# A change to a kernel

A Trainium2 kernel in raw Bass. Each change is traced through the code before it is run; then its result is given, and at the end why.

## The inputs

The reference program's inputs, by name, type and shape:

~~~text
x: float32 [32, 128, 128]
ctx_1024: float32 [32, 128, 128]
mask_1x1xSxS2_ik0: int32 [1, 1, 128, 128]
L0_attn_Wq: float32 [128, 128]
L0_attn_bq: float32 [128]
L0_attn_Wk: float32 [32, 128]
L0_attn_bk: float32 [32]
L0_attn_Wv: float32 [32, 128]
L0_attn_bv: float32 [32]
L0_attn_Wo: float32 [128, 128]
L0_attn_bo: float32 [128]
L0_xattn_w_q: float32 [128, 128]
L0_xattn_b_q: float32 [128]
L0_xattn_w_k: float32 [128, 128]
L0_xattn_b_k: float32 [128]
L0_xattn_w_v: float32 [128, 128]
L0_xattn_b_v: float32 [128]
L0_xattn_w_o: float32 [128, 128]
L0_xattn_b_o: float32 [128]
L0_ffn_sg_w: float32 [256, 128]
L0_ffn_su_w: float32 [256, 128]
L0_ffn_sd_w: float32 [128, 256]
L0_ffn_router_w: float32 [8, 128]
L0_ffn_routing_bias: float32 [8]
L0_ffn_wg: float32 [8, 256, 128]
L0_ffn_wu: float32 [8, 256, 128]
L0_ffn_wd: float32 [8, 128, 256]
L1_attn_Wq: float32 [1024, 128]
L1_attn_Wk: float32 [1024, 128]
L1_attn_Wv: float32 [1024, 128]
L1_attn_Wo: float32 [128, 1024]
L1_attn_rel_bias: float32 [32, 16]
L1_xattn_Wq: float32 [128, 128]
L1_xattn_bq: float32 [128]
L1_xattn_Wk: float32 [128, 128]
L1_xattn_bk: float32 [128]
L1_xattn_Wv: float32 [128, 128]
L1_xattn_bv: float32 [128]
L1_xattn_Wo: float32 [128, 128]
L1_xattn_bo: float32 [128]
L1_ffn_router_w: float32 [128, 8]
L1_ffn_w1: float32 [8, 128, 128]
L1_ffn_w2: float32 [8, 128, 128]
L1_ffn_shared_gate_up: float32 [128, 256]
L1_ffn_shared_down: float32 [128, 128]
L1_ffn_shared_gate_w: float32 [128, 1]
~~~

## The kernel

This version passes the check below. Parts that the changes do not touch are left out, as marked.

~~~python
from contextlib import ExitStack
from dataclasses import dataclass
from typing import Callable
import numpy as np
import concourse.bass as bass
from concourse import mybir
ALU = mybir.AluOpType
ACT = mybir.ActivationFunctionType
AX = mybir.AxisListType
F32 = mybir.dt.float32
F32R = mybir.dt.float32r
BF16 = mybir.dt.bfloat16
I32 = mybir.dt.int32
B, S, D = 32, 128, 128
H, HD = 16, 8
G = 2
NG = B // G
GT = G * S
RING = 4
PAIRS = 2
HU = H // PAIRS // 2
PARTS = 3
WINDOWS = ((0, PARTS), (1, PARTS), (2, PARTS))
ROWS = sum(hi - lo for lo, hi in WINDOWS) * HD
HALVES = 2
HH = H // HALVES
BASE = 64
TILE, SLOT = 32, 16
SHIFT = 2
FA, SA, LA, MA, VA = 5, 4, 3, 3, 3
EPS = 1e-5
class At:
    STEPS = G * RING
    def __init__(self, reg, k):
        self.reg, self.k = reg, k
    def batch(self, mul, add=0):
        if self.reg is None:
            return self.k * mul + add
        return self.reg * (self.STEPS * mul) + (self.k * mul + add)
    def group(self, mul, add=0):
        if self.reg is None:
            return (self.k // G) * mul + add
        return self.reg * (self.STEPS // G * mul) + ((self.k // G) * mul + add)
    def turn(self, mul, add=0, ahead=0):
        k = (self.k + ahead) // self.STEPS + add
        return mul * k if self.reg is None else self.reg * mul + mul * k
    def pair(self, mul, ahead=0, add=0):
        k = (self.k // G + ahead) // 2 + add
        return mul * k if self.reg is None else self.reg * (self.STEPS // G // 2 * mul) + mul * k
    def has(self, lo, hi):
        return self.reg is not None or lo <= self.k <= hi
def need(engine, semaphore, value):
    if isinstance(value, int) and value <= 0:
        return
    engine.wait_ge(semaphore, value)
def apart(engine, t, turns):
    if t.reg is not None:
        engine.sem_inc(turns, 1)
# ... lines 59 to 102 left out
def joined_steps(engine, lead, lead_emit, emit, first, loops, last, handed=None, ask=0):
# ... lines 104 to 125 left out
        self.lead = None
    def steps(self):
        return range(self.lead.first, self.lead.begun)
class Prepare:
    LATE = 2
    PIECES = 4
    def __init__(self, splits=(), folds=(), by_rel=None):
        self.splits, self.folds, self.by_rel = splits, folds, by_rel
    def cuts(self, n):
        at = [n * i // self.PIECES for i in range(self.PIECES + 1)]
# ... lines 136 to 146 left out
    def load(self, engine, step, of_steps, pieces, loaded):
        each = -(-len(pieces) // of_steps)
        for staging, source in pieces[step * each:(step + 1) * each]:
            engine.dma_start(staging, source).then_inc(loaded, 16)
# ... lines 151 to 154 left out
    def load_bias(self, sp, by_rel_stored, bias_loaded):
        _, by_rel_dram, bias = self.by_rel
        sp.wait_ge(by_rel_stored, 16)
        for h in range(KVH):
            sp.dma_start(bias[:, h % 2, h // 2, :], bass.AP(by_rel_dram, h * S * RELS + S - 1, [[RELS - 1, S], [1, S]])).then_inc(bias_loaded, 16)
        sp.wait_ge(bias_loaded, 16 * KVH)
    def take_hi(self, nc, act, i, early_loaded, late_loaded, hi_made):
# ... lines 162 to 166 left out
        nc.scalar.copy(hi, whole).then_inc(hi_made, 1)
    def take_lo(self, nc, pool, i, hi_made, lo_made):
        whole, hi, lo = self.split_pieces()[i]
        pool.wait_ge(hi_made, i + 1)
        nc.gpsimd.tensor_tensor(lo, whole, hi.bitcast(F32), ALU.subtract).then_inc(lo_made, 1)
# ... lines 172 to 182 left out
class Norm:
    SLOTS = 8
    def __init__(self, nc, ctx):
        def sb(label, shape):
            return ctx.enter_context(nc.sbuf_tensor(label, shape, F32))
# ... lines 188 to 199 left out
    def aggregate(self, nc, slot):
        return nc.vector.bn_aggr(self.moments[:, slot, :], self.stats[:, slot, :])
    def finish(self, nc, pool, slot, batch, n, var_ready, count, finished, step=None, moments=None, var_eps=None):
# ... lines 203 to 214 left out
    def take_stats(self, nc, x_sb, slot, batch):
        return nc.vector.bn_stats(self.stats[:, slot, :], row(x_sb, batch))
def row(x_sb, batch):
    return x_sb[:, bass.ds(batch, 1), :].rearrange("s a d -> s (a d)")
class Opening:
    PIECES = (0, 4, 8, 16, 24, 32)
    def __init__(self, nc, sem, ctx, a, x_sb, norm, ident, identb, by_rel):
        def sb(label, shape, dt=F32):
            return ctx.enter_context(nc.sbuf_tensor(f"load_{label}", shape, dt))
        self.a, self.x_sb, self.norm, self.ident, self.identb, self.by_rel = a, x_sb, norm, ident, identb, by_rel
# ... lines 225 to 230 left out
        self.ident_step, self.stats_taken, self.moments_ready = sem("ident_step"), sem("stats_taken"), sem("moments_ready")
        self.var_ready, self.rstd_ready = sem("var_ready"), sem("rstd_ready")
# ... lines 233 to 239 left out
    def load_x(self, sp, i):
        these = self.batches(i)
        part = slice(these.start, these.stop)
        sp.dma_start(self.x_sb[:, part, :], self.a["x"][part].rearrange("b s d -> s b d")).then_inc(self.x_loaded[i], 16)
# ... lines 244 to 246 left out
    def place_ones(self, engine, QK):
        engine.wait_ge(self.ones_ready, 1)
        for p in range(RING):
            for half in range(HALVES):
                at = half * BASE + ROWS
                engine.dma_start(QK[p][at:at + SHIFT, 1], self.ones[:]).then_inc(self.ones_placed, 16)
    def make_ident(self, nc, pool):
# ... lines 254 to 259 left out
        nc.gpsimd.tensor_copy(self.identb[:], ident[:]).then_inc(ident_step, 1)
        pool.wait_ge(ident_step, 3)
    def finish(self, nc, pool, i):
        these = self.batches(i)
        pool.wait_ge(self.moments_ready, i + 1)
        self.norm.finish(nc, pool, these.start, these.start, len(these), self.var_ready, i + 1, self.rstd_ready, None, self.moments, self.var_eps)
    def take_stats(self, nc, dve, i):
        dve.wait_ge(self.x_loaded[i], 16)
        for b in self.batches(i):
            last = nc.vector.bn_stats(self.stats[:, b, :], row(self.x_sb, b))
        last.then_inc(self.stats_taken, 1)
        dve.wait_ge(self.stats_taken, i + 1)
        for b in self.batches(i):
            last = nc.vector.bn_aggr(self.moments[:, b, :], self.stats[:, b, :])
        last.then_inc(self.moments_ready, 1)
# ... lines 275 to 284 left out
    def keep_table(self, nc, act, ps_rel):
        act.wait_ge(self.rel_made, 1)
        nc.scalar.copy(self.by_rel[:], ps_rel).then_inc(self.rel_ready, 1)
def head_attention(nc, sem, name, x_sb, norm, ident, identb, QK, layers, mask, scale, prepare, opening, make_lead, staging, make_follow, handed):
    with ExitStack() as ctx:
        tiles = ExitStack()
        def sb(label, shape, dt=F32):
            return tiles.enter_context(nc.sbuf_tensor(f"{name}_{label}", shape, dt))
        def psum(label, shape, dt=F32):
            return tiles.enter_context(nc.psum_tensor(f"{name}_{label}", shape, dt))
        ps_max = psum("ps_max", [S, 2, HU * S])
        ps_xv = psum("ps_xv", [D, 2, GT])
        ps_exp = psum("ps_exp", [S, 2, HU * S])
        ps_qk = psum("ps_qk", [D, 2, GT])
        ps_pv = psum("ps_pv", [S, 512])
        ps_out = psum("ps_out", [S, 4, 128])
        lead = None if make_lead is None else make_lead(tiles, ps_max, ps_exp, ps_pv, ps_out, ps_xv, ps_qk)
        NL = len(layers)
        NB_ALL, NG_ALL = NL * B, NL * NG
        kv_src = [source for _, source in layers]
        wq, wk, wv, wo = ([sb(f"w{c}{i}", [D, D]) for i in range(NL)] for c in "qkvo")
        bq, bk, bv = ([sb(f"b{c}{i}", [D, 1]) for i in range(NL)] for c in "qkv")
        bo = [sb(f"bo{i}", [S, D]) for i in range(NL)]
        xn = sb("xn", [S, G, D])
        xnT = [sb(f"xnT{p}", [D, GT]) for p in range(RING)]
        kvT = [sb(f"kvT{p}", [D, GT]) for p in range(RING)]
        qk_full = sb("qk_full", [D, 2, GT])
# ... lines 312 to 319 stand in the diff
        oT_spread = sb("oT_spread", [D, 2, S])
        o_tok = sb("o_tok", [S, H, HD])
        oT = sb("oT", [D, S])
        qk_dram = [nc.dram_tensor(f"{name}_qk_parts{p}", (2, PARTS, D, GT), BF16) for p in range(RING)]
        ps_shiftT = ps_qk[0:SHIFT * H, 0, 0:S // 2].bitcast(BF16)
        o_spread = ps_pv[:, 0:2 * S].rearrange("q (h d) -> q h d", d=SLOT)
        masked = mask is not None
# ... lines 327 to 335 left out
        turns_sp, turns_pool, turns_dve = sem("turns_sp"), sem("turns_pool"), sem("turns_dve")
        loaded, qk_loaded = [sem(f"loaded{i}") for i in range(NL)], [sem(f"qk_loaded{i}") for i in range(NL)]
        mask_step = sem("mask_step")
        moments_ready, var_ready, rstd_ready = sem("moments_ready"), sem("var_ready"), sem("rstd_ready")
        v_zeroed, v_filled = sem("v_zeroed"), sem("v_filled")
        prep_early, prep_late, prep_folds = sem("prep_early"), sem("prep_late"), sem("prep_folds")
        prep_hi, prep_lo, prep_fold = sem("prep_hi"), sem("prep_lo"), sem("prep_fold")
        by_rel_stored, bias_loaded = sem("by_rel_stored"), sem("bias_loaded")
        xn_ready = sem("xn_ready")
# ... lines 345 to 350 stand in the diff
        v_ready = sem("v_ready")
        split_step = sem("split_step")
        qk_stored = [sem.keep(f"qk_stored{p}") for p in range(2)]
# ... lines 354 to 360 stand in the diff
        shift_placed = [sem(f"shift_placed{p}") for p in range(2)]
        exp_scored = sem("exp_scored")
        exp_done = sem("exp_done")
        pv_done = sem("pv_done")
        spread_ready = sem("spread_ready")
        spread_turned = sem("spread_turned")
        recip_ready = sem("recip_ready")
        o_ready = sem("o_ready")
        oT_made = sem("oT_made")
        oT_ready = sem("oT_ready")
        y_made = sem("y_made")
        x_biased = sem("x_biased")
        x_done = sem("x_done")
        stats_taken = sem("stats_taken")
        LOADS = 4 + 3 * masked
        N_SPLIT = 4 + masked
        SPLITS = N_SPLIT + 4
        FIRST, LAST = -2 * FA - 1, NB_ALL + 2
# ... lines 379 to 382 left out
        LATE_SPLIT, FOLDS = (NB_ALL - 11, NB_ALL - 7) if NL > 1 else (WORK + 10, NB_ALL - 12)
        CLEAR = NB_ALL - CLEARS + 1
        FRONTS = {NB_ALL - 4: (-1,), NB_ALL - 3: (0, 1), NB_ALL - 2: (2, 3), NB_ALL - 1: (4,), NB_ALL: (5,), NB_ALL + 2: (6,)}
        OPEN_POOL, OPEN_DVE = {1 - 2 * FA: 3, 3 - 2 * FA: 4}, {FIRST: 2, FIRST + 1: 3, FIRST + 2: 4}
        SPLIT_PIECES = prepare.n_early()
        def normed(engine, group):
            engine.wait_ge(rstd_ready, norm.SLOTS // G + NG_ALL - NG + (group + 1) * MG // G)
        def over(engine):
            engine.wait_ge(x_done, NB_ALL)
# ... lines 392 to 394 left out
        def slot(t, ahead=0):
            return (t.k // G + ahead) % RING
        def layer_of(t, group):
            return min((t.k // G + group) // NG, NL - 1)
        def layer_at(t, batch):
            return min((t.k + batch) // B, NL - 1)
        def kv_of(t, group):
            return xnT if kv_src[layer_of(t, group)] is None else kvT
        def rows_of(half, n):
# ... lines 404 to 409 stand in the diff
            w = layers[i][0]
            for dst, src in ((wq, w["q"]), (wk, w["k"]), (bq, w["bq"]), (bk, w["bk"])):
                engine.dma_start(dst[i][:], src).then_inc(qk_loaded[i], 16)
        def load_vo_weights(engine, i):
            w = layers[i][0]
            for dst, src in ((wv, w["v"]), (wo, w["o"]), (bv, w["bv"]), (bo, w["bo"])):
                engine.dma_start(dst[i][:], src).then_inc(loaded[i], 16)
        def sp_program(sp):
            if kv_src[0] is not None:
                sp.dma_start(kvT[0][:], kv_src[0][:, 0:GT]).then_inc(kv_loaded[0], 16)
            if opening is not None:
                for i in range(len(Opening.PIECES) - 1):
                    opening.load_x(sp, i)
                opening.place_ones(sp, QK)
# ... lines 424 to 428 left out
            if masked:
                sp.dma_start(mask_in[:, 0, :], mask[0]).then_inc(loaded[0], 16)
                for r in range(2):
                    sp.dma_start(mask_in[r * BASE:(r + 1) * BASE, 1, :], mask[1][(1 - r) * BASE:(2 - r) * BASE, :]).then_inc(loaded[0], 16)
# ... lines 433 to 435 left out
            def emit(t):
                if t.has(-2 * LA, 2 * NG_ALL - 1 - 2 * LA):
                    p, half = slot(t, LA), t.k % 2
                    if half == 0:
                        if opening is not None and t.k == -2 * LA:
                            sp.wait_ge(opening.ones_placed, 16 * HALVES * RING)
                        sp.wait_ge(qk_stored[p % 2], t.pair(16, LA, 1))
                        apart(sp, t, turns_sp)
                        need(sp, exp_scored, t.batch(PAIRS))
                        apart(sp, t, turns_sp)
                    row = 0
                    for lo, hi in WINDOWS:
                        n = (hi - lo) * HD
                        source = bass.AP(qk_dram[p], half * HH * GT, [[H * GT, n], [(PARTS + lo) * D * GT, 2], [1, HH * GT]])
                        sp.dma_start(QK[p][half * BASE + row:half * BASE + row + n].rearrange("r c h t -> r c (h t)"), source).then_inc(qk_placed[p], 16)
                        row += n
                if t.has(1 - MA, NB_ALL - MA):
                    p, j = (t.k + MA - 1) // G % RING, (t.k + MA - 1) % G
# ... lines 454 to 462 stand in the diff
                    need(sp, v_made, t.group(1, FA + 2 - RING))
                    apart(sp, t, turns_sp)
                    need(sp, qk_made, t.group(1, FA + 2 - RING))
                    apart(sp, t, turns_sp)
                    sp.dma_start(kvT[p][:], kv_src[to][:, bass.ds(t.group(GT, (FA + 1 - to * NG) * GT), GT)]).then_inc(kv_loaded[p], 16)
                if t.reg is None and prepare.splits and t.k in LATE_LOAD:
# ... lines 469 to 475 left out
                if t.reg is None and t.k == NB_ALL - 2 and follow.sp_tables is not None:
# ... lines 477 to 479 left out
        def pool_program(pool):
            pool.sem_inc(rstd_ready, norm.SLOTS // G)
# ... lines 482 to 493 left out
            def split(t):
# ... lines 495 to 498 left out
                for c in range(2):
                    pool.wait_ge(qk_ready, t.group(2, FA * 2 + c + 1))
# ... lines 501 to 503 left out
                    def did(ins):
                        nonlocal a
                        a += 1
                        ins.then_inc(split_step, 1)
                        pool.wait_ge(split_step, t.group(SPLITS, FA * SPLITS + a))
# ... lines 509 to 521 left out
            def emit(t):
                even = t.k % 2 == 0
                if masked and t.reg is None and t.k == FIRST:
                    pool.wait_ge(mask_step, 8)
                if not even and t.has(1 - 2 * FA, 2 * NG_ALL - 1 - 2 * FA):
                    split(t)
                    of = layer_of(t, FA)
                    if t.k == 2 * (of * NG - FA) + 1:
                        pool.wait_ge(loaded[of], 16 * LOADS)
                    pool.wait_ge(xn_ready, t.group(1, FA + 1))
                    xg = x_sb[:, bass.ds(t.group(G, (FA - of * NG) * G), G), :]
                    nc.gpsimd.tensor_tensor(xg, xg, bo[of][:].unsqueeze(1).to_broadcast([S, G, D]), ALU.add).then_inc(x_biased, 1)
                if opening is not None and t.reg is None and t.k in OPEN_POOL:
                    opening.finish(nc, pool, OPEN_POOL[t.k])
                if even and t.has(4, NB_ALL + 2):
                    pool.wait_ge(moments_ready, t.group(1, -1))
# ... lines 538 to 553 left out
        def dve_program(dve):
# ... lines 555 to 559 left out
            def read_masks():
                nc.vector.memset(ones[:], 1.0).then_inc(mask_step, 1)
                dve.wait_ge(loaded[0], 16 * LOADS)
# ... lines 563 to 574 left out
            def normalise(t):
                need(dve, xnT_made, t.group(1, FA + 1))
                if layer_of(t, FA + 1) > 0:
                    dve.wait_ge(rstd_ready, t.group(1, FA + 2 - NG + norm.SLOTS // G))
                    apart(dve, t, turns_dve)
                elif lead is not None and t.reg is None and t.k <= 1:
                    dve.wait_ge(lead.rstd_ready, norm.SLOTS // G + (NG if t.k == 1 else t.k // G + FA + 2))
                elif opening is not None and t.reg is None and t.k < LOOPS[0][0]:
                    dve.wait_ge(opening.rstd_ready, 1 + opening.piece_of(min(t.k - FIRST + 1, B - 1) if t.k < LOOPS[0][0] - 2 else B - 1))
                for j in range(G):
                    last = norm.normalise(nc, xn[:, j, :], x_sb, t.group(G, (FA + 1 - layer_of(t, FA + 1) * NG) * G + j))
                last.then_inc(xn_ready, 1)
            def maxima(t, v):
# ... lines 588 to 636 stand in the diff
                    if t.k == NB_ALL - 1:
                        follow.dve_logits(dve)
                    if t.k == NB_ALL:
                        follow.dve_choose(dve)
                    if t.k == NB_ALL + 1:
                        follow.dve_combine(dve)
            def lead_emit(t):
# ... lines 644 to 648 left out
        def act_program(act):
# ... lines 650 to 652 left out
            def exponents(t, v):
                act.wait_ge(exp_scored, t.batch(PAIRS, v + 1))
                need(act, pv_done, t.batch(PAIRS, -PAIRS + v + 1))
                nc.scalar.activation(E[:, :, heads_of(v), :], ps_exp[:].rearrange("k a (h q) -> k a h q", h=HU), ACT.Exp,
                                     scale=scale).then_inc(exp_done, 1)
            def emit(t):
                now, nxt, prev = t.has(0, NB_ALL - 1), t.has(1 - MA, NB_ALL - MA), t.has(1, NB_ALL)
# ... lines 660 to 674 stand in the diff
                    act.wait_ge(xnT_made, t.group(1, FA + 1))
                    need(act, qk_made, t.group(1, FA + 1 - RING))
                    need(act, v_made, t.group(1, FA + 1 - RING))
# ... lines 678 to 703 stand in the diff
                    act.wait_ge(opening.rel_ready, 1)
                    prepare.spread_bias(act, by_rel_stored)
                if t.reg is None and WORK <= t.k < WORK + 16 and prepare.folds:
                    prepare.load(act, t.k - WORK, 16, prepare.sources(prepare.folds), prep_folds)
                if opening is not None and t.reg is None and t.k == FIRST + 7:
                    opening.keep_table(nc, act, ps_pv[:, 0:RELS])
                if t.reg is None and prepare.splits:
# ... lines 711 to 714 left out
                if t.reg is None:
                    if t.k == NB_ALL - 3:
# ... lines 717 to 723 left out
            follow.act(act)
        def pe_program(pe):
            if opening is not None:
                pe.wait_ge(opening.ident_step, 3)
            def count_masks():
                pe.wait_ge(mask_step, 3)
                nc.tensor.matmul(ps_xv[:, 0, 0:S], ones[:], keep[:, 1, :], start=True, stop=True).then_inc(mask_step, 1)
            def take_banks(t):
                if t.k == FIRST:
                    pe.wait_ge(lead.qk_ready, 2 * NG - 2)
                if t.k == 1 - 2 * FA:
                    pe.wait_ge(lead.qk_ready, 2 * NG)
                if t.k == -MA:
                    pe.wait_ge(lead.biased, B)
                if t.k == 0:
                    pe.wait_ge(lead.pT_ready, B)
                    pe.wait_ge(lead.v_ready, NG)
                    pe.wait_ge(lead.o_ready, B)
                if t.k == 1:
                    pe.wait_ge(lead.x_done, B)
            def scores(t, v):
                with_max, with_exp = t.has(-MA, NB_ALL - MA - 1), t.has(0, NB_ALL - 1)
                q_of, e_of = (t.k + MA) // G % RING, slot(t)
                max_of, exp_of = (slice(j * S, (j + 1) * S) for j in ((t.k + MA) % G, t.k % G))
                if with_max:
                    if v == 0:
                        pe.wait_ge(qk_placed[q_of], t.turn(96, 1, MA))
                    need(pe, max_taken, t.batch(PAIRS, MA * PAIRS + v))
                if with_exp:
                    if v == 0:
                        pe.wait_ge(shift_placed[t.k % 2], t.group(32, 32))
                    need(pe, exp_done, t.batch(PAIRS, v))
                for half in range(HALVES):
                    for r in range(2):
                        here, there = slice(r * BASE, (r + 1) * BASE), slice((1 - r) * BASE, (2 - r) * BASE)
                        if masked and with_max:
                            nc.tensor.matmul(ps_max[here, half, :].rearrange("q (h k) -> q h k", h=HU), identb[here, here],
                                             drop_q[here].unsqueeze(1).to_broadcast([BASE, HU, S]), start=True, stop=False, skip_group_check=True)
                        if masked and with_exp:
                            nc.tensor.matmul(ps_exp[there, 1 - half, :].rearrange("k (h q) -> k h q", h=HU), identb[here, here],
                                             drop_k[here].unsqueeze(1).to_broadcast([BASE, HU, S]), start=True, stop=False, skip_group_check=True)
                for half in range(HALVES):
                    for i in range(HU):
# ... lines 767 to 771 left out
                        if with_exp:
                            rows = rows_of(1 - half, ROWS + SHIFT)
                            last_exp = nc.tensor.matmul(ps_exp[:, 1 - half, i * S:(i + 1) * S], QK[e_of][rows, 1, h, exp_of], QK[e_of][rows, 0, h, exp_of],
# ... lines 775 to 779 left out
            def values(t, v, back):
                p, j = (t.k - back) // G % RING, (t.k - back) % G
                if v == 0:
                    pe.wait_ge(v_ready, t.group(1, 1))
                    need(pe, o_ready, t.batch(1, -back))
                pe.wait_ge(exp_done, t.batch(PAIRS, v + 1 - PAIRS * back))
                for half in range(HALVES):
                    for i in range(HU):
                        h = v * HU + i
                        window = (half * HH + h) * TILE + half * SLOT
                        last = nc.tensor.matmul(ps_pv[TILE * i:TILE * (i + 1), v * S:(v + 1) * S], V[p][:, j, window:window + TILE], E[:, half, h, :],
                                                start=half == 0, stop=half == 1, skip_group_check=True)
                last.then_inc(pv_done, 1)
            def transpose_x(t):
                pe.wait_ge(xn_ready, t.group(1, FA + 1))
                need(pe, v_ready, t.group(1, VA))
# ... lines 796 to 818 stand in the diff
                last.then_inc(v_made, 1)
# ... lines 820 to 836 stand in the diff
                need(pe, x_done, t.batch(1, -2))
                nc.tensor.matmul(ps_out[:, 1, :], oT[:], wo[layer_at(t, -2)][:], start=True, stop=True).then_inc(y_made, 1)
            def emit(t):
                even = t.k % 2 == 0
                now, nxt, prev = t.has(0, NB_ALL - 1), t.has(1 - MA, NB_ALL - MA), t.has(1, NB_ALL)
                front = even and t.has(-2 * FA, 2 * NG_ALL - 2 - 2 * FA)
                if lead is not None and t.reg is None:
                    take_banks(t)
                if masked and t.reg is None and t.k == FIRST:
                    count_masks()
                if masked and t.reg is None and t.k == FIRST + 1:
                    pe.wait_ge(mask_step, 8)
                scores(t, 0)
                if prev:
                    values(t, 1, 1)
# ... lines 852 to 871 stand in the diff
                    if t.k == NB_ALL - 3:
                        pe.wait_ge(max_taken, PAIRS * NB_ALL)
                        pe.wait_ge(v_ready, NG_ALL)
                    for j in FRONTS.get(t.k, ()):
                        follow.pe_front(pe, Turn(None, j))
            def lead_emit(t):
                if t.reg is None and t.k == lead.join + 2:
                    pe.wait_ge(xnT_ready, 1)
# ... lines 880 to 883 left out
KVH, WD = 4, 64
FEAT = KVH * WD
REP = H // KVH
# ... lines 887 to 908 left out
def shared_heads(nc, sem, name, x_sb, norm, ident, folded, bias, ctx, bank_scores, bank_pT_v, bank_o, bank_xy, bank_k, bank_q):
    def sb(label, shape, dt=F32, side="left"):
        return ctx.enter_context(nc.sbuf_tensor(f"{name}_{label}", shape, dt, side=side))
    wq, wk, wv, wo = folded
    xn = sb("xn", [S, G, D], side="right")
    xnT = [sb(f"xnT{p}", [D, GT], side="right") for p in range(RING)]
# ... lines 915 to 918 left out
    neg_max = [sb(f"neg_max{p}", [S, KVH]) for p in range(2)]
# ... lines 920 to 924 left out
    oT = sb("oT", [128, 2, S])
# ... lines 926 to 931 left out
    moments_ready, var_ready, rstd_ready, turns_pool = sem("moments_ready"), sem("var_ready"), sem("rstd_ready"), sem("turns_pool")
    xn_ready, xT_made, xT_ready = sem("xn_ready"), sem("xT_made"), sem("xT_ready")
    qk_made, qk_ready, v_made, v_ready = sem("qk_made"), sem("qk_ready"), sem("v_made"), sem("v_ready")
# ... lines 935 to 937 left out
    pv_done, o_ready, y_made, x_done = sem("pv_done"), sem("o_ready"), sem("y_made"), sem("x_done")
    stats_taken, turns_dve = sem("stats_taken"), sem("turns_dve")
    FG, AHEAD, BEGUN = 3, 3, 16
# ... lines 941 to 943 left out
    def pool_step(t):
        pool = nc.gpsimd
        if t.reg is None and t.k == FIRST:
            pool.sem_inc(rstd_ready, norm.SLOTS // G)
        if t.k % 2 == 1 and t.has(3, B + 1):
            pool.wait_ge(moments_ready, t.group(1, 0))
# ... lines 950 to 957 left out
    def dve_step(t):
        even = t.k % 2 == 0
# ... lines 960 to 965 left out
        if t.has(1, B):
            dve.wait_ge(y_made, t.batch(1, 0))
            xb = row(x_sb, t.batch(1, -1))
            nc.vector.tensor_tensor(xb, ps_xy[:, GT:GT + D], xb, ALU.add).then_inc(x_done, 1)
        if t.has(-AHEAD, B - 1 - AHEAD):
# ... lines 971 to 973 left out
            nc.vector.tensor_tensor(scores[p][:], ps_scores[:, :, 0:2 * S].rearrange("q r (j k) -> q r j k", j=2), bias[:], ALU.add).then_inc(biased, 1)
            dve.wait_ge(biased, t.batch(1, AHEAD + 1))
            nc.vector.tensor_reduce(neg_max[p][:], scores[p][:].rearrange("q r j k -> q (r j) k"), AX.X, ALU.max, negate=True).then_inc(max_ready, 1)
        if t.has(0, B - 1):
            dve.wait_ge(pv_done, t.batch(1, 1))
            need(dve, y_made, t.batch(1, 0))
            nc.vector.tensor_copy(oT[:], ps_o[:, 0:2, :]).then_inc(o_ready, 1)
        if not even and t.has(-2 * FG - 1, 2 * NG - 2 * FG - 3):
            normalise(t)
        if t.has(1, B):
            dve.wait_ge(x_done, t.batch(1, 0))
            apart(dve, t, turns_dve)
            norm.take_stats(nc, x_sb, (t.k - 1) % norm.SLOTS, t.batch(1, -1)).then_inc(stats_taken, 1)
        if even and t.has(2, B):
            dve.wait_ge(stats_taken, t.batch(1, 0))
            apart(dve, t, turns_dve)
            dve.wait_ge(rstd_ready, t.group(1, 0))
# ... lines 991 to 993 left out
            last.then_inc(moments_ready, 1)
    act = nc.scalar
    def act_step(t):
        now = t.has(0, B - 1)
        front = t.k % 2 == 0 and t.has(-2 * FG, 2 * NG - 2 - 2 * FG)
        if now:
            act.wait_ge(pT_made, t.batch(1, 1))
            need(act, pv_done, t.batch(1, 0))
            nc.scalar.copy(probsT[:], ps_pT[:]).then_inc(pT_ready, 1)
        if front:
# ... lines 1004 to 1006 left out
            nc.scalar.copy(xnT[par(t, 2 * FG)][:], ps_xy[:, 0:GT]).then_inc(xT_ready, 1)
# ... lines 1008 to 1013 left out
        if front:
            for i, (dst, src) in enumerate(((Q, ps_q), (K, ps_k))):
# ... lines 1016 to 1018 left out
                nc.scalar.copy(dst[par(t, 2 * FG)][:], src[:]).then_inc(qk_ready, 1)
        if t.k % 2 == 1 and t.has(-1, 2 * NG - 3):
            act.wait_ge(v_made, t.group(1, 2))
            need(act, pv_done, t.batch(1, -1))
            nc.scalar.copy(V[par(t, 1)][:], ps_v[:]).then_inc(v_ready, 1)
    pe = nc.tensor
    def pe_step(t):
        even = t.k % 2 == 0
        now = t.has(0, B - 1)
        front = even and t.has(-2 * FG, 2 * NG - 2 - 2 * FG)
# ... lines 1029 to 1034 left out
        if t.has(1, B):
            pe.wait_ge(o_ready, t.batch(1, 0))
# ... lines 1037 to 1039 left out
            last.then_inc(y_made, 1)
        if t.has(-AHEAD, B - 1 - AHEAD):
            p, b = par(t, AHEAD), (t.k + AHEAD) % G
            pe.wait_ge(qk_ready, t.group(2, 2 * ((t.k % G + AHEAD) // G) + 2))
# ... lines 1044 to 1056 left out
        if now:
# ... lines 1058 to 1065 left out
            last.then_inc(pv_done, 1)
# ... lines 1067 to 1079 left out
    def act_early(front, part):
        if part == 0:
            act.wait_ge(xT_made, front + 1)
            nc.scalar.copy(xnT[front][:], ps_k[:, 0, :]).then_inc(xT_ready, 1)
        else:
            act.wait_ge(qk_made, 2 * front + part)
            nc.scalar.copy((Q, K)[part - 1][front][:], ps_k[:]).then_inc(qk_ready, 1)
    def pe_early(front, part):
        if part == 0:
            pe.wait_ge(xn_ready, front + 1)
# ... lines 1090 to 1093 left out
        else:
            if part == 1:
                pe.wait_ge(xT_ready, front + 1)
            else:
                pe.wait_ge(qk_ready, 2 * front + 1)
# ... lines 1099 to 1103 left out
NMG = B // MG
MT = MG * S
EXP = 8
SLOTS = 16
# ... lines 1108 to 1113 left out
    def uses(self, mul, add=0):
# ... lines 1115 to 1143 left out
def experts(nc, sem, name, x_sb, norm, ident, QK, w, small, matrices, layer, out, ctx, normed, over):
# ... lines 1145 to 1153 left out
    def sb(label, shape, dt=F32, stack=ctx):
        return stack.enter_context(nc.sbuf_tensor(f"{name}_{label}", shape, dt))
# ... lines 1156 to 1173 left out
    xnT = [spare[1][:, p] for p in range(2)]
# ... lines 1175 to 1179 left out
    xn_ready, xT_made, xnT_ready, xh_ready = sem("xn_ready"), sem("xT_made"), sem("xnT_ready"), sem("xh_ready")
# ... lines 1181 to 1183 left out
    def psum(label, shape):
        return ctx.enter_context(nc.psum_tensor(f"{name}_{label}", shape, F32))
# ... lines 1186 to 1203 left out
    stats_taken, moments_ready = sem("stats_taken"), sem("moments_ready")
    var_ready, rstd_ready = sem("var_ready"), sem("rstd_ready")
    turns_dve, turns_pool = sem("turns_dve"), sem("turns_pool")
# ... lines 1207 to 1226 left out
    def buffer(t, c, group=0):
        return ((t.k + group) * C + c) % HB
    def gate_of(t, c, group=0):
# ... lines 1230 to 1232 left out
    def wait_lo(engine, t, c, group=0):
# ... lines 1234 to 1241 left out
    def sp_rest(sp):
# ... lines 1243 to 1250 left out
        def emit(t):
# ... lines 1252 to 1261 left out
            if is_last and t.has(1, NMG):
# ... lines 1263 to 1265 left out
                sp.dma_start(out[these].rearrange("b s d -> s b d"), x_sb[:, these, :]).then_inc(x_stored, 16)
# ... lines 1267 to 1380 left out
    def dve_rest(dve):
# ... lines 1382 to 1397 left out
        def make_hidden(t, c):
            row, up = chunks[c]
# ... lines 1400 to 1421 left out
        def take_lo(t, c, group=0):
# ... lines 1423 to 1427 left out
        def emit(t):
            now, prev = t.has(0, NMG - 1), t.has(1, NMG)
# ... lines 1430 to 1481 left out
    def act_rest(act):
# ... lines 1483 to 1489 left out
        def take_hi(t, c, group=0):
# ... lines 1491 to 1500 left out
        def emit(t):
            now, prev = t.has(0, NMG - 1), t.has(1, NMG)
# ... lines 1503 to 1538 left out
    def pe_rest(pe):
# ... lines 1540 to 1566 left out
        def emit(t):
            now, prev = t.has(0, NMG - 1), t.has(1, NMG)
# ... lines 1569 to 1606 left out
HALF_B = B // 2
# ... lines 1608 to 1611 left out
def sparse_experts(nc, sem, name, x_sb, norm, ident, QK, w, small, matrices, ctx, normed, over, blank, ahead):
    def sb(label, shape, dt=F32, stack=ctx):
        return stack.enter_context(nc.sbuf_tensor(f"{name}_{label}", shape, dt))
    def psum(label, shape):
        return ctx.enter_context(nc.psum_tensor(f"{name}_{label}", shape, F32))
# ... lines 1617 to 1619 left out
    xnT = [sb(f"xnT{p}", [D, MT]) for p in range(2)]
# ... lines 1621 to 1628 left out
    before, ones = sb("before", [S, S], BF16), sb("ones", [S, S], BF16)
# ... lines 1630 to 1639 left out
    slot = sb("slot", [S, 2, HALF_B])
# ... lines 1641 to 1667 left out
    xn_ready, xT_made, xnT_ready, xh_ready, xl_ready = sem("xn_ready"), sem("xT_made"), sem("xnT_ready"), sem("xh_ready"), sem("xl_ready")
# ... lines 1669 to 1676 left out
    loaded = [sem.keep(f"gathered{choice}") for choice in range(2)]
    weights_ready, weighed = sem("weights_ready"), sem("weighed")
    mixed, stats_taken, moments_ready, var_ready, rstd_ready = sem("mixed"), sem("stats_taken"), sem("moments_ready"), sem("var_ready"), sem("rstd_ready")
# ... lines 1680 to 1708 left out
    def half(h, n):
# ... lines 1710 to 1874 left out
    def dve_rest(dve):
# ... lines 1876 to 1890 left out
        def take_out(u):
            dve.wait_ge(last_done, u + 1)
            high, low = ps_y[u % 2][:, 0:D], ps_y[u % 2][:, D:2 * D]
# ... lines 1894 to 2024 left out
    def pe_rest(pe):
        over(pe)
        expert = {}
        def first_products(u):
            if routed(u):
# ... lines 2030 to 2033 left out
                high, low = (m[:, bass.ds(expert[u] * 4, 4), :].rearrange("d a f -> d (a f)") for m in (gate_up_hi, gate_up_lo))
                pe.wait_ge(rl_ready, n + 1)
                x_hi, x_lo = rh[n % 3][:], rl[n % 3][:]
            else:
                high, low = (m[:, 0:4, :].rearrange("d a f -> d (a f)") for m in (gate_up_hi, gate_up_lo))
# ... lines 2039 to 2052 left out
        def last_products(u):
# ... lines 2054 to 2058 left out
            for c in range(2):
                at = bass.ds(expert[u] * 2 + c, 1) if routed(u) else slice(c, c + 1)
# ... lines 2061 to 2107 left out
def decoder(nc, a, out):
    scale = HD ** -0.5
    with ExitStack() as ctx:
        def sb(stack, label, shape, dt=F32):
            return stack.enter_context(nc.sbuf_tensor(label, shape, dt))
        x_sb = sb(ctx, "x_sb", [S, B, D])
        norm = Norm(nc, ctx)
        ident, identb = sb(ctx, "ident", [D, D]), sb(ctx, "identb", [D, D], BF16)
        bias = sb(ctx, "bias", [S, 2, 2, S])
        QK = [sb(ctx, f"QK{p}", [D, 2, HH, GT], BF16) for p in range(RING)]
        sems, first_sems, ahead = Semaphores(nc), Semaphores(nc), Ahead()
# ... lines 2119 to 2132 left out
        def splits(staging, layer, made):
            whole = [sb(staging, f"experts{layer}_whole{i}", [128, len(CHUNKS[layer]), 128]) for i in range(Prepare.LATE)]
            if layer == 0:
                gate_up_hi, gate_up_lo, down = made
                n = (EXP + 1) * 2
                first, second = slice(0, n), slice(n, 2 * n)
# ... lines 2139 to 2154 left out
        with ExitStack() as shared:
            folded = [sb(shared, f"shared1_{c}", [D, FEAT]) for c in "qkvo"]
            with ExitStack() as first:
                made = matrices(first, 0)
                small = router_tiles(first, 0)
                with ExitStack() as staging:
                    by_rel = sb(staging, "by_rel", [D, RELS])
                    by_rel_dram = nc.dram_tensor("by_rel_dram", (KVH, S, RELS), F32)
# ... lines 2163 to 2229 left out
def layout(i):
# ... lines 2231 to 2243 left out
    def padded(*columns):
        m = np.zeros((columns[0].shape[0], SLOTS), np.float32)
        at = 0
# ... lines 2247 to 2288 left out
~~~

## The check

Each version is built for the chip and then run in the instruction-level simulator with its race detector on. The run must end, and the outputs must be finite and agree with the reference within bounds. A version can fail by a data race, a semaphore race, a deadlock, NaN or inf, wrong values, a read of memory that it has not written, or a refusal by the build. The simulator fills memory that was never written with NaN and refuses most reads of bytes that still belong to an earlier tile.

## Change 1, to the kernel above

~~~diff
--- before.py
+++ after.py
@@ -312,8 +312,7 @@
         rest = sb("rest", [D, GT])
         parts = [sb(f"parts{p}", [D, 2, PARTS, GT], BF16) for p in range(2)]
         V = [sb(f"V{p}", [S, G, H * TILE + SLOT]) for p in range(RING)]
-        neg_max = sb("neg_max", [S, HALVES, HH])
-        shift = sb("shift", [S, HALVES, SHIFT, HH], BF16)
+        neg_max = [sb(f"neg_max{p}", [S, HALVES, HH]) for p in range(2)]
         shiftT = [sb(f"shiftT{p}", [SHIFT * H, S], BF16) for p in range(2)]
         E = sb("E", [S, HALVES, HH, S])
         recip = sb("recip", [S, H])
@@ -345,6 +344,7 @@
         xnT_made = sem("xnT_made")
         xnT_ready = sem("xnT_ready")
         kv_loaded = [sem(f"kv_loaded{p}") for p in range(RING)]
+        q_made = sem("q_made")
         qk_made = sem("qk_made")
         qk_ready = sem("qk_ready")
         v_made = sem("v_made")
@@ -354,7 +354,6 @@
         qk_placed = [sem(f"qk_placed{p}") for p in range(RING)]
         max_scored = sem("max_scored")
         max_taken = sem("max_taken")
-        shift_hi = sem("shift_hi")
         shift_ready = sem("shift_ready")
         shiftT_made = sem("shiftT_made")
         shiftT_ready = sem("shiftT_ready")
@@ -404,6 +403,11 @@
             return slice(half * BASE, half * BASE + n)
         def heads_of(v):
             return slice(v * HU, (v + 1) * HU)
+        def shift_of(t, ahead):
+            return neg_max[(t.k + ahead) % 2][:].rearrange("q a h -> q (a h)").bitcast(BF16).rearrange("q (a h i) -> q a h i", a=HALVES, i=SHIFT)
+        def q_turn(t):
+            first = t.reg is None and t.k // G == -FA
+            return t.k % 2 == (1 if first and lead is not None else 0) and t.has(-2 * FA, 2 * NG_ALL - 2 - 2 * FA)
         def v_heads(tile):
             return tile[:, :, SLOT:SLOT + H * TILE].rearrange("s j (h d) -> s j h d", d=TILE)
         def load_qk_weights(engine, i):
@@ -454,9 +458,9 @@
                     turned = shiftT[(t.k + MA - 1) % 2]
                     sp.wait_ge(shiftT_ready, t.batch(1, MA))
                     apart(sp, t, turns_sp)
-                    for half in range(HALVES):
-                        at = half * BASE + ROWS
-                        sp.dma_start(QK[p][at:at + SHIFT, 0, :, j * S:j * S + S], turned[half * SHIFT * HH:(half + 1) * SHIFT * HH, :]).then_inc(shift_placed[(t.k + MA - 1) % 2], 16)
+                    for i in range(SHIFT):
+                        at = ROWS + i
+                        sp.dma_start(QK[p][at:at + BASE + 1:BASE, 0, :, j * S:j * S + S], turned[i:SHIFT * H:SHIFT, :]).then_inc(shift_placed[(t.k + MA - 1) % 2], 16)
                 to = layer_of(t, FA + 1)
                 if kv_src[to] is not None and t.k % 2 == 0 and t.has(-2 * FA, 2 * NG_ALL - 4 - 2 * FA):
                     p = slot(t, FA + 1)
@@ -588,49 +592,48 @@
                 if t.has(-MA, NB_ALL - MA - 1):
                     dve.wait_ge(max_scored, t.batch(PAIRS, MA * PAIRS + v + 1))
                     if v == 0:
-                        need(dve, shift_ready, t.batch(1, MA))
-                    nc.vector.tensor_reduce(neg_max[:, :, heads_of(v)], ps_max[:].rearrange("q a (h k) -> q a h k", h=HU),
+                        need(dve, shiftT_made, t.batch(1, MA - 1))
+                    nc.vector.tensor_reduce(neg_max[(t.k + MA) % 2][:, :, heads_of(v)], ps_max[:].rearrange("q a (h k) -> q a h k", h=HU),
                                             AX.X, ALU.max, negate=True).then_inc(max_taken, 1)
             def emit(t):
                 odd = t.k % 2 == 1
                 if masked and t.reg is None and t.k == FIRST:
                     make_drops()
                 maxima(t, 0)
-                if t.has(2, NB_ALL + 1):
-                    dve.wait_ge(y_made, t.batch(1, -1))
-                    dve.wait_ge(x_biased, t.group(1, 0))
-                    xb = row(x_sb, t.batch(1, -2 - layer_at(t, -2) * B))
-                    nc.vector.tensor_tensor(xb, ps_out[:, 1, :], xb, ALU.add).then_inc(x_done, 1)
-                    dve.wait_ge(x_done, t.batch(1, -1))
+                if t.has(3, NB_ALL + 2):
+                    dve.wait_ge(x_done, t.batch(1, -2))
                     apart(dve, t, turns_dve)
-                    norm.take_stats(nc, x_sb, (t.k - 2) % norm.SLOTS, t.batch(1, -2 - layer_at(t, -2) * B)).then_inc(stats_taken, 1)
+                    norm.take_stats(nc, x_sb, (t.k - 3) % norm.SLOTS, t.batch(1, -3 - layer_at(t, -3) * B)).then_inc(stats_taken, 1)
                 if odd and t.has(-2 * FA - 1, 2 * NG_ALL - 2 * FA - 3):
                     normalise(t)
+                if not odd and t.has(4, NB_ALL + 2):
+                    dve.wait_ge(stats_taken, t.batch(1, -2))
+                    apart(dve, t, turns_dve)
+                    dve.wait_ge(rstd_ready, t.group(1, -1))
+                    apart(dve, t, turns_dve)
+                    for j in range(G):
+                        last = norm.aggregate(nc, (t.k - 4 + j) % norm.SLOTS)
+                    last.then_inc(moments_ready, 1)
+                maxima(t, 1)
+                if t.has(-MA, NB_ALL - MA - 1):
+                    dve.wait_ge(max_taken, t.batch(PAIRS, (MA + 1) * PAIRS))
+                    low, high = (shift_of(t, MA)[:, :, :, i] for i in range(SHIFT))
+                    nc.vector.tensor_tensor(low, neg_max[(t.k + MA) % 2][:], high, ALU.subtract).then_inc(shift_ready, 1)
                 if t.has(1, NB_ALL):
                     dve.wait_ge(spread_turned, t.batch(1, 0))
                     nc.vector.reciprocal(recip[:], o_spread[:, :, HD]).then_inc(recip_ready, 1)
                     dve.wait_ge(recip_ready, t.batch(1, 0))
                     need(dve, oT_made, t.batch(1, -1))
                     nc.vector.tensor_tensor(o_tok[:], o_spread[:, :, 0:HD], recip[:].unsqueeze(2).to_broadcast([S, H, HD]), ALU.mult).then_inc(o_ready, 1)
-                maxima(t, 1)
-                if t.has(-MA, NB_ALL - MA - 1):
-                    dve.wait_ge(max_taken, t.batch(PAIRS, (MA + 1) * PAIRS))
-                    need(dve, shiftT_made, t.batch(1, MA))
-                    nc.vector.tensor_copy(shift[:, :, 0, :], neg_max[:]).then_inc(shift_hi, 1)
-                    dve.wait_ge(shift_hi, t.batch(1, MA + 1))
-                    nc.vector.tensor_tensor(shift[:, :, 1, :], neg_max[:], shift[:, :, 0, :], ALU.subtract).then_inc(shift_ready, 1)
+                if t.has(2, NB_ALL + 1):
+                    dve.wait_ge(y_made, t.batch(1, -1))
+                    dve.wait_ge(x_biased, t.group(1, 0))
+                    xb = row(x_sb, t.batch(1, -2 - layer_at(t, -2) * B))
+                    nc.vector.tensor_tensor(xb, ps_out[:, 1, :], xb, ALU.add).then_inc(x_done, 1)
                 if opening is not None and t.reg is None and t.k in OPEN_DVE:
                     opening.take_stats(nc, dve, OPEN_DVE[t.k])
                 if opening is not None and t.reg is None and t.k == FIRST + 4:
                     opening.fold_table(nc, dve)
-                if odd and t.has(3, NB_ALL + 1):
-                    dve.wait_ge(stats_taken, t.batch(1, -1))
-                    apart(dve, t, turns_dve)
-                    dve.wait_ge(rstd_ready, t.group(1, 0))
-                    apart(dve, t, turns_dve)
-                    for j in range(G):
-                        last = norm.aggregate(nc, (t.k - 3 + j) % norm.SLOTS)
-                    last.then_inc(moments_ready, 1)
                 if t.reg is None:
                     for j in FRONTS.get(t.k, ()):
                         follow.dve_front(dve, Turn(None, j))
@@ -660,15 +663,22 @@
                 front = t.k % 2 == 0 and t.has(-2 * FA, 2 * NG_ALL - 2 - 2 * FA)
                 if now:
                     exponents(t, 0)
-                if prev:
-                    act.wait_ge(pv_done, t.batch(PAIRS, 0))
-                    need(act, spread_turned, t.batch(1, -1))
-                    nc.scalar.copy(oT_spread[:].rearrange("d u q -> d (u q)"), ps_pv[:, 0:2 * S]).then_inc(spread_ready, 1)
                 if nxt:
                     q = (t.k + MA - 1) % 2
                     act.wait_ge(shiftT_made, t.batch(1, MA))
                     need(act, shift_placed[q], t.group(32, 32))
                     nc.scalar.copy(shiftT[q][:], ps_shiftT).then_inc(shiftT_ready, 1)
+                if prev:
+                    act.wait_ge(pv_done, t.batch(PAIRS, 0))
+                    need(act, spread_turned, t.batch(1, -1))
+                    nc.scalar.copy(oT_spread[:].rearrange("d u q -> d (u q)"), ps_pv[:, 0:2 * S]).then_inc(spread_ready, 1)
+                if t.has(2, NB_ALL + 1):
+                    of = layer_at(t, -2)
+                    if t.k == of * B + 2:
+                        act.wait_ge(loaded[of], 16 * LOADS)
+                    act.wait_ge(oT_made, t.batch(1, -1))
+                    need(act, y_made, t.batch(1, -2))
+                    nc.scalar.activation(oT[:], ps_out[:, 0, :], ACT.Identity, bias=bv[of][:, 0:1]).then_inc(oT_ready, 1)
                 if t.reg is None and t.k == NB_ALL:
                     follow.act_route(act)
                 if front:
@@ -678,26 +688,22 @@
                     nc.scalar.copy(xnT[slot(t, FA)][:], ps_xv[:, 0, :]).then_inc(xnT_ready, 1)
                 if now:
                     exponents(t, 1)
+                if q_turn(t):
+                    if t.k // G == layer_of(t, FA) * NG - FA:
+                        act.wait_ge(qk_loaded[layer_of(t, FA)], 64)
+                    act.wait_ge(q_made, t.group(1, FA + 1))
+                    need(act, split_step, t.group(SPLITS, (FA - 1) * SPLITS + N_SPLIT))
+                    nc.scalar.activation(qk_full[:, 0, :], ps_qk[:, 0, :], ACT.Identity, bias=bq[layer_of(t, FA)][:, 0:1]).then_inc(qk_ready, 1)
                 if t.k % 2 == 1 and t.has(1 - 2 * FA, 2 * NG_ALL - 1 - 2 * FA):
-                    if t.k == 1 + 2 * (layer_of(t, FA) * NG - FA):
-                        act.wait_ge(qk_loaded[layer_of(t, FA)], 64)
                     act.wait_ge(qk_made, t.group(1, FA + 1))
                     need(act, split_step, t.group(SPLITS, FA * SPLITS))
-                    nc.scalar.activation(qk_full[:, 0, :], ps_qk[:, 0, :], ACT.Identity, bias=bq[layer_of(t, FA)][:, 0:1]).then_inc(qk_ready, 1)
                     nc.scalar.activation(qk_full[:, 1, :], ps_qk[:, 1, :], ACT.Identity, bias=bk[layer_of(t, FA)][:, 0:1]).then_inc(qk_ready, 1)
-                if t.k % 2 == 0 and t.has(-2 * VA, 2 * NG_ALL - 2 - 2 * VA):
-                    if t.k == -2 * VA:
+                if t.k % 2 == 1 and t.has(1 - 2 * VA, 2 * NG_ALL - 1 - 2 * VA):
+                    if t.k == 1 - 2 * VA:
                         act.wait_ge(v_filled, RING)
                     act.wait_ge(v_made, t.group(1, VA + 1))
-                    need(act, pv_done, t.batch(PAIRS, 0))
+                    need(act, pv_done, t.group(PAIRS * G, 0))
                     nc.scalar.copy(v_heads(V[slot(t, VA)])[:, :, :, 0:HD], ps_xv[:, 1, :].rearrange("s (j h d) -> s j h d", j=G, d=HD)).then_inc(v_ready, 1)
-                if prev:
-                    of = layer_at(t, -1)
-                    if t.k == of * B + 1:
-                        act.wait_ge(loaded[of], 16 * LOADS)
-                    act.wait_ge(oT_made, t.batch(1, 0))
-                    need(act, y_made, t.batch(1, -1))
-                    nc.scalar.activation(oT[:], ps_out[:, 0, :], ACT.Identity, bias=bv[of][:, 0:1]).then_inc(oT_ready, 1)
                 if lead is None and t.reg is None and BULK[0] <= t.k < BULK[1]:
                     prepare.load(act, t.k - BULK[0], BULK[1] - BULK[0], prepare.early(), prep_early)
                 if opening is not None and t.reg is None and t.k == LAST - 8:
@@ -796,23 +802,28 @@
                 for j in range(G):
                     last = nc.tensor.transpose(ps_xv[:, 0, j * S:(j + 1) * S], xn[:, j, :], ident[:])
                 last.then_inc(xnT_made, 1)
-            def project_qk(t):
+            def project_q(t):
                 p, of = slot(t, FA), layer_of(t, FA)
-                if t.k == 2 * (of * NG - FA) + 1:
+                if t.k // G == of * NG - FA:
                     pe.wait_ge(qk_loaded[of], 64)
                 pe.wait_ge(xnT_ready, t.group(1, FA + 1))
-                if kv_src[of] is not None:
-                    pe.wait_ge(kv_loaded[p], t.turn(16, 1 - of * NG // RING, 2 * FA))
                 need(pe, qk_ready, t.group(2, 2 * FA))
                 if t.has(1 - MA, NB_ALL - MA):
                     pe.wait_ge(shiftT_ready, t.batch(1, MA))
-                nc.tensor.matmul(ps_qk[:, 0, :], wq[of][:], xnT[p][:], start=True, stop=True)
+                nc.tensor.matmul(ps_qk[:, 0, :], wq[of][:], xnT[p][:], start=True, stop=True).then_inc(q_made, 1)
+            def project_k(t):
+                p, of = slot(t, FA), layer_of(t, FA)
+                if kv_src[of] is not None:
+                    pe.wait_ge(kv_loaded[p], t.turn(16, 1 - of * NG // RING, 2 * FA))
+                pe.wait_ge(qk_ready, t.group(2, 2 * FA + 1))
+                if t.has(1 - MA, NB_ALL - MA):
+                    pe.wait_ge(shiftT_ready, t.batch(1, MA))
                 nc.tensor.matmul(ps_qk[:, 1, :], wk[of][:], kv_of(t, FA)[p][:], start=True, stop=True).then_inc(qk_made, 1)
             def project_v(t):
                 p, of = slot(t, VA), layer_of(t, VA)
-                if t.k == 2 * (of * NG - VA):
+                if t.k == 2 * (of * NG - VA) + 1:
                     pe.wait_ge(loaded[of], 16 * LOADS)
-                pe.wait_ge(xnT_ready, t.group(1, FA + 1) if t.has(-2 * FA, 2 * NG_ALL - 2 * FA - 2) else NG_ALL)
+                pe.wait_ge(xnT_ready, t.group(1, FA + 1) if t.has(1 - 2 * FA, 2 * NG_ALL - 2 * FA - 1) else NG_ALL)
                 need(pe, v_ready, t.group(1, VA))
                 for j in range(G):
                     last = nc.tensor.matmul(ps_xv[:, 1, j * D:(j + 1) * D], kv_of(t, VA)[p][:, j * S:(j + 1) * S], wv[of][:], start=True, stop=True)
@@ -820,17 +831,17 @@
             def turn_shift(t):
                 pe.wait_ge(shift_ready, t.batch(1, MA))
                 need(pe, shiftT_ready, t.batch(1, MA - 1))
-                qk = t.group(2, 2 * FA)
+                qk = t.group(2, 2 * FA + t.k % 2)
                 need(pe, qk_ready, min(2 * NG_ALL, qk) if t.reg is None else qk)
-                nc.tensor.transpose(ps_shiftT, shift[:].rearrange("q a i h -> q (a i h)"), identb[:]).then_inc(shiftT_made, 1)
+                nc.tensor.transpose(ps_shiftT, shift_of(t, MA - 1).rearrange("q a h i -> q (a h i)"), identb[:]).then_inc(shiftT_made, 1)
             def turn_spread(t):
                 pe.wait_ge(spread_ready, t.batch(1, 0))
                 for i in range(2):
                     last = nc.tensor.transpose(ps_pv[:, i * S:(i + 1) * S], oT_spread[:, i, :], ident[:])
                 last.then_inc(spread_turned, 1)
             def turn_o(t):
-                pe.wait_ge(o_ready, t.batch(1, 0))
-                need(pe, x_done, t.batch(1, -1))
+                pe.wait_ge(o_ready, t.batch(1, -1))
+                need(pe, x_done, t.batch(1, -2))
                 nc.tensor.transpose(ps_out[:, 0, :], o_tok[:].rearrange("s h d -> s (h d)"), ident[:]).then_inc(oT_made, 1)
             def output(t):
                 pe.wait_ge(oT_ready, t.batch(1, -1))
@@ -852,20 +863,22 @@
                 if nxt:
                     turn_shift(t)
                 if t.has(2, NB_ALL + 1):
-                    output(t)
+                    turn_o(t)
                 if front:
                     transpose_x(t)
+                if not even and t.has(1 - 2 * VA, 2 * NG_ALL - 1 - 2 * VA):
+                    project_v(t)
                 scores(t, 1)
                 if prev:
                     turn_spread(t)
+                if t.has(2, NB_ALL + 1):
+                    output(t)
+                if q_turn(t):
+                    project_q(t)
                 if not even and t.has(1 - 2 * FA, 2 * NG_ALL - 1 - 2 * FA):
-                    project_qk(t)
-                if even and t.has(-2 * VA, 2 * NG_ALL - 2 - 2 * VA):
-                    project_v(t)
+                    project_k(t)
                 if now:
                     values(t, 0, 0)
-                if prev:
-                    turn_o(t)
                 if opening is not None and t.reg is None and t.k == FIRST + 6:
                     opening.multiply_table(nc, pe, ps_pv[:, 0:RELS])
                 if t.reg is None:
~~~

### Trace

1. Hunks in order.
 - Tiles: `shift` goes, `neg_max` becomes two tiles of 64 bytes per partition.
 - Semaphores: `q_made` added, `shift_hi` removed.
 - Helpers `shift_of` (bf16 view of `neg_max`) and `q_turn`.
 - SP: shift placement is one DMA per part `i`, destination partitions `at` and `at+64`.
 - DVE: statistics one step later (batch t-3), aggregation on even steps, second maxima and shift before the reciprocal, x update last.
 - ACT: shiftT copy before the spread copy; oT moves to step t for batch t-2; q and k copies split; V copy moves to odd steps.
 - PE: `project_qk` splits into `project_q` and `project_k`; `project_v` goes odd; `turn_o` takes batch t-2; `turn_shift` reads the view.

2. Space: `shift` was 2\*2\*8\*2 = 64 bytes, the second `neg_max` is 2\*8\*4 = 64 bytes. Net zero. The semaphore count is also unchanged.

3. The view. `[S,16]` fp32 bitcast gives `[S,32]` bf16, split a=2, h=8, i=2. Index i=1 is the upper half of the word, a truncated bf16, and i=0 is the lower. The subtract reads full `neg_max` and `high`, and writes `low` into the same words. Could the write spoil an operand? Each output element depends only on its own word, and a later element's word is not touched. `high` is never written. Exact remainder rounded to bf16 gives high+low close to the maximum, as good as before. Is the read of `neg_max` ordered? `dve.wait_ge(max_taken, t.batch(PAIRS, (MA + 1) * PAIRS))` covers both reductions. The Trainium skill (VectorE page) says the DRAIN does not make such a same-engine read safe, and this wait does. Both inputs start at partition 0, so the quadrant warning has no case.

4. Parity and reuse. DVE at t writes tile (t+3)%2 for batch t+3. PE at t reads `shift_of(t, MA - 1)`, tile (t+2)%2, after `shift_ready` >= t+3, the subtract issued at step t-1. Overwrite at t needs the transpose of batch t+1 done: that is the (t+2)th, and the wait is `shiftT_made` >= t+MA-1 = t+2. At t=-3 the wait is -1, skipped. At t=-1 it is 1, batch 0's transpose, whose tile 0 is rewritten for batch 2. Exact.

5. Placement. Transposed rows are a\*16 + h\*2 + i. `turned[i:32:2]` is 16 rows in (a,h) order. ROWS = (3+2+1)\*8 = 48, so i=0 goes to partitions 48 and 112, i=1 to 49 and 113, each with 8 heads by 128. Both sides hold 2048 elements in order a, h, s. Partition steps are in dim 0 on both sides, the form the Trainium skill asks for in "DMA: Bandwidth & Descriptors". Two DMAs of 16 give 32, matching `t.group(32, 32)`. The last slice bound is 114, inside 128.

6. Bank of `ps_qk`: 2\*256\*4 = 2 KiB, so q, k and `ps_shiftT` share one. Can PE write while ACT reads?
 - Even t=2g: `turn_shift` waits `qk_ready` 2(g+5), all earlier copies. `project_q` waits the same and `shiftT_ready` t+3.
 - Odd t: `turn_shift` waits 2(g+5)+1, so q has been copied. `project_k` waits 2(g+5)+1 and `shiftT_ready` t+3.
 - k's start flag clears bits only. q data was already read, and nothing accumulates.
 - Tail: `min(2 * NG_ALL, qk)` caps the count after fronts end.
 First group with a lead: `q_turn` is false at -10 and true at -9, after `take_banks` has waited `lead.qk_ready` 2\*NG. PE then issues q and waits for qk_ready 1; ACT's q copy needs only `q_made` 1, so k follows. At -8, g=-4, q again on the even step, `q_made` 2.

7. `qk_full[:, 0]` is overwritten at even t after split_step (g+4)\*SPLITS + N_SPLIT. Is that beyond the pool's reads of the previous q? The pool loop takes c=0 then c=1, and SPLITS = N_SPLIT + 4; the body that assigns the counts is left out. The printed names agree with N_SPLIT finishing c=0: 4+masked, then 4 for c=1. At t=-8 the wait is N_SPLIT, reachable since the pool's c=0 needs only qk_ready 1. The k copy waits for the whole previous split, (g+5)\*SPLITS.

8. V. At odd t=2g+1 ACT overwrites the slot of group g-1 with group g+3. The last reader is `values(2g, 1, 1)`. pv_done after it is 2\*2g = 4g, and the wait is `t.group(PAIRS * G, 0)` = 4g. Exact. First odd step -5 carries the `v_filled` wait. `ps_xv` is one bank: `project_v` waits `xnT_ready` g+6, so ACT's read of half 0 is finished; the next `transpose_x` at group g+1 waits v_ready g+4, the copy of group g+3. The last `xnT_ready` limit, odd step NB_ALL-11, gives NG_ALL, agreeing with the else branch. xnT slot reuse waits qk_made and v_made g+2, and v of group g+1 is from odd step of group g-2. q's read is before k in PE order, and matmuls complete in program order; `project_k` also waits on ACT's q copy.

9. Output chain. `turn_o` at t needs o_ready t-1 (DVE step t-1) and x_done t-2, DVE's read of batch t-3 from `ps_out`. ACT's oT waits oT_made t-1 and y_made t-2. `output` waits oT_ready t-1, x_done t-2. DVE adds after y_made t-1. `o_tok` of batch t-1 is overwritten after oT_made t-1, which is batch t-2's transpose. Ranges 2..NB_ALL+1 yield B per layer. First trip t=2: o_ready 1, x_done skipped.

10. Cycle check over one step. PE: scores0, values(1,1), shift, turn_o, `transpose_x` or `project_v`, scores1, turn_spread, output, q and k projections, values(0,0). ACT: exp0, shiftT, spread, oT, xnT, exp1, q, k, V. DVE: max0, stats, normalise or aggregation, max1, shift, reciprocal, o_tok, x. scores1 wants max0 and exp0. The reciprocal wants turn_spread, which follows scores1 and wants ACT's spread copy, whose pv_done 2t is already met. `output` wants ACT's oT, fed by turn_o before scores1. `values(t,0,0)` wants o_ready t, needing turn_spread and oT_made t-1, both earlier. No edge returns to a later instruction.

11. Statistics. Step t: batch t-3, x_done t-2. Aggregation on even t takes batches t-4 and t-3, wait stats_taken t-2, the count after this step's. At t=4: slots 0 and 1, stats_taken 2, rstd_ready group(1,-1)=1, the value the old t=3 step used. Pool at t=4 waits moments_ready 1, met. Last t=NB_ALL+2 covers the final two batches, before `dve_front(6)` of the same step. Would a register loop start too early? `LOOPS` is left out, but the pool's existing `even and t.has(4, ...)` has the same lower limit for even steps.

12. Nothing found breaks. The riskiest access is the in-place low half of `neg_max`, closed by the max_taken wait before it, and by `need(dve, shiftT_made, t.batch(1, MA - 1))` for reuse. Left uncertain are the unseen split counts and the loop bounds. Forecast: it passes.

Verdict before the run: it passes the check (chance of passing: 87 in 100).

### Result

The version passed the check. It also gave the right result on a Trainium2 chip.

## Why change 1 passed

A near version deadlocked:

~~~text
DeadlockException: Deadlock detected!
simulate(): machine quiescent with 13 timeline(s) still parked — deadlock:
  Core 0: ACT waits for PE, PE waits for ACT.
  The program has branches, so an instruction said to be still to come may never run.
  Core 0: ACT is stuck at I-12520 (TensorCopy, kernel.py:685): cross1_xnT_made (Sem118) is 0 and must be >= 1. PE I-23287 (Matmult, kernel.py:800) would add 1, but comes 2 instructions after I-23285, where PE is stuck; 15 more instructions would add to it.
  Core 0: PE is stuck at I-23285 (EventSemaphore, just before kernel.py:800): shared1_qk_ready (Sem235) is 30 and must be >= 32. ACT I-12539 (TensorCopy, kernel.py:1029) would add 1, b
~~~

From that version to this one:

~~~diff
--- before.py
+++ after.py
@@ -406,4 +406,7 @@
         def shift_of(t, ahead):
             return neg_max[(t.k + ahead) % 2][:].rearrange("q a h -> q (a h)").bitcast(BF16).rearrange("q (a h i) -> q a h i", a=HALVES, i=SHIFT)
+        def q_turn(t):
+            first = t.reg is None and t.k // G == -FA
+            return t.k % 2 == (1 if first and lead is not None else 0) and t.has(-2 * FA, 2 * NG_ALL - 2 - 2 * FA)
         def v_heads(tile):
             return tile[:, :, SLOT:SLOT + H * TILE].rearrange("s j (h d) -> s j h d", d=TILE)
@@ -686,6 +689,6 @@
                 if now:
                     exponents(t, 1)
-                if front:
-                    if t.k == 2 * (layer_of(t, FA) * NG - FA):
+                if q_turn(t):
+                    if t.k // G == layer_of(t, FA) * NG - FA:
                         act.wait_ge(qk_loaded[layer_of(t, FA)], 64)
                     act.wait_ge(q_made, t.group(1, FA + 1))
@@ -735,5 +738,5 @@
                 if t.k == FIRST:
                     pe.wait_ge(lead.qk_ready, 2 * NG - 2)
-                if t.k == -2 * FA:
+                if t.k == 1 - 2 * FA:
                     pe.wait_ge(lead.qk_ready, 2 * NG)
                 if t.k == -MA:
@@ -802,5 +805,5 @@
             def project_q(t):
                 p, of = slot(t, FA), layer_of(t, FA)
-                if t.k == 2 * (of * NG - FA):
+                if t.k // G == of * NG - FA:
                     pe.wait_ge(qk_loaded[of], 64)
                 pe.wait_ge(xnT_ready, t.group(1, FA + 1))
@@ -871,5 +874,5 @@
                 if t.has(2, NB_ALL + 1):
                     output(t)
-                if front:
+                if q_turn(t):
                     project_q(t)
                 if not even and t.has(1 - 2 * FA, 2 * NG_ALL - 1 - 2 * FA):
~~~

The change could most easily break where the lead stage `shared1` hands its banks to this stage. PE runs `take_banks` first in a step. At t = 1 - 2 * FA = -9 it waits `lead.qk_ready` 2 * NG = 32. At t = -10 the `FIRST + 1` step still has `transpose_x` to issue, and ACT's `xnT` copy needs `xnT_made` 1 before ACT reaches its last two `shared1` Q and K copies.

The near version had the 32 wait at `t.k == -2 * FA`, because it issued the first q product on the even step. The message shows the circle: PE stopped at `shared1_qk_ready` 30 of 32, just before the transposes. ACT stopped at `cross1_xnT_made` 0 of 1, with the `shared1` copy, ACT I-12539, still to come.

Here `q_turn` holds the first q product, with a lead, until -9. The wait can then stay one step later: PE issues the transposes, ACT passes its copy and supplies 31 and 32, and only then does q write `ps_qk`, as the wait order requires. The deciding rule comes from code and message: a wait must not precede, on its own queue, the instruction that lets the other engine reach its increment. Moving only the wait, with q left at -10, would put q before it; not run.

The trace in hindsight. The forecast was right. Step 6 came closest: it put q at -9 after the 32 wait, but never tested why -10 fails. Step 10's "No edge returns to a later instruction" was drawn from one steady step and left out the handover from the lead, where the near version locked.

Two details are false. Step 6, "needs only `q_made` 1": ACT's copy at -9 also waits `qk_loaded` 64. Step 3, "as good as before": truncating the high part allows a remainder about twice that of rounding, so the error bound of the low part about doubles.

Steps 7 and 11 leaned on left-out split counts and `LOOPS`; the pass settles both in the simulator. The chip's right result is the evidence for the in-place subtract there.

To carry over. When a product moves to an earlier step beside a stage handover, walk the earlier stage's last steps and the later stage's first steps on each engine's queue: the handover wait must precede the first write to the bank yet follow whatever lets the other engine finish the earlier stage's use of that bank.
